# Tensor-engine schedule of the gate projections: a two-half first gate, later turns and projections, warm-up transposes, and matching ACT and DVE orders

A Trainium2 kernel in raw Bass, reviewed for correctness before it was run.

## The reference

~~~python
import numpy as np
import jax
import jax.numpy as jnp
def _softmax(x, axis=-1):
    return jax.nn.softmax(x, axis=axis)
def _gelu(x):
    return jax.nn.gelu(x, approximate=True)
def _silu(x):
    return jax.nn.silu(x)
def _sigmoid(x):
    return jax.nn.sigmoid(x)
def _layernorm(x, axis=-1, eps=1e-05):
    m = jnp.mean(x, axis=axis, keepdims=True)
    v = jnp.var(x, axis=axis, keepdims=True)
    return (x - m) / jnp.sqrt(v + eps)
def _scatter_add(tgt, idx, src, axis=0):
    return tgt.at[idx].add(src)
def _segment_sum(src, seg, n):
    return jax.ops.segment_sum(src, seg, n)
kernel_name = 'mk_lm_tower_d1_tok_ids2048_r4_a5365d'
def setup_inputs(seed: int=0):
    np.random.seed(seed)
    _w = jnp.asarray
    def _rec_inputs():
        import jax
        import jax.numpy as jnp
        _rk = jax.random.key(seed)
        x = jax.random.randint(jax.random.fold_in(_rk, 1), (2, 1024), 0, 12096, jnp.int32)
        return x
    x = _rec_inputs()
    def _L0_tok_setup():
        import jax, jax.numpy as jnp
        import numpy as np
        ADDED_TOKENS_OFFSET = 8000
        VQGAN_START = 8000
        VQGAN_END = 12096
        IMAGE_TOKEN_OFFSET = 8000
        VOCAB = 8000
        VQ_VOCAB = 4096
        EMBED_DIM = 512
        VQ_DIM = 64
        B, S = (8, 1024)
        key = jax.random.key(seed)
        k1, k2, k3, k4 = jax.random.split(key, 4)
        x = jax.random.randint(k1, (B, S), 0, VQGAN_END, dtype=jnp.int64 if jax.config.jax_enable_x64 else jnp.int32)
        tok_emb = jax.random.normal(k2, (VOCAB, EMBED_DIM), dtype=jnp.float32) * 0.02
        codebook = jax.random.normal(k3, (VQ_VOCAB, VQ_DIM), dtype=jnp.float32) * 0.02
        proj_w = jax.random.normal(k4, (EMBED_DIM, VQ_DIM), dtype=jnp.float32) * 0.02
        return {'x': x, 'tok_emb': tok_emb, 'codebook': codebook, 'proj_w': proj_w}
    _L0_tok_all = _L0_tok_setup()
    _L0_tok_in = {k: v for k, v in _L0_tok_all.items() if k in ('tok_emb', 'codebook', 'proj_w')}
    del _L0_tok_all
    def _L0_attn_setup():
        import jax, jax.numpy as jnp
        import numpy as np
        C_GATE = 8.0
        key = jax.random.key(seed)
        k1, k2, k3 = jax.random.split(key, 3)
        bsz, seqlen, emb_dim, head_dim = (4, 1024, 512, 128)
        x = jax.random.normal(k1, (bsz, seqlen, emb_dim), dtype=jnp.float32)
        W_in = jax.random.normal(k2, (2 * emb_dim, emb_dim), dtype=jnp.float32) * emb_dim ** (-0.5)
        a_param = jax.random.normal(k3, (head_dim,), dtype=jnp.float32)
        return {'x': x, 'W_in': W_in, 'a_param': a_param}
    _L0_attn_all = _L0_attn_setup()
    _L0_attn_in = {k: v for k, v in _L0_attn_all.items() if k in ('W_in', 'a_param')}
    del _L0_attn_all
    def _L0_ffn_setup():
        import jax, jax.numpy as jnp
        import numpy as np
        B, S, H = (4, 512, 512)
        E = 8
        F = H // E
        TOPK = 2
        LORA_R = 16
        LORA_SCALE = 1.0
        key = jax.random.key(seed)
        ks = jax.random.split(key, 7)
        x = jax.random.normal(ks[0], (B, S, H), dtype=jnp.float32)
        G = jax.random.normal(ks[1], (H, E), dtype=jnp.float32)
        gate_w = jax.random.normal(ks[2], (E, F, H), dtype=jnp.float32) * np.float32(np.sqrt(2.0 / H))
        up_w = jax.random.normal(ks[3], (E, F, H), dtype=jnp.float32) * np.float32(np.sqrt(2.0 / H))
        down_w = jax.random.normal(ks[4], (E, H, F), dtype=jnp.float32) * np.float32(np.sqrt(2.0 / F))
        lora_A = jax.random.normal(ks[5], (E, LORA_R, H), dtype=jnp.float32) * np.float32(np.sqrt(2.0 / H))
        lora_B = jax.random.normal(ks[6], (E, H, LORA_R), dtype=jnp.float32) * np.float32(np.sqrt(2.0 / LORA_R))
        return {'x': x, 'G': G, 'gate_w': gate_w, 'up_w': up_w, 'down_w': down_w, 'lora_A': lora_A, 'lora_B': lora_B}
    _L0_ffn_all = _L0_ffn_setup()
    _L0_ffn_in = {k: v for k, v in _L0_ffn_all.items() if k in ('G', 'gate_w', 'up_w', 'down_w', 'lora_A', 'lora_B')}
    del _L0_ffn_all
    return {'x': x, 'L0_tok_tok_emb': _L0_tok_in['tok_emb'], 'L0_tok_codebook': _L0_tok_in['codebook'], 'L0_tok_proj_w': _L0_tok_in['proj_w'], 'L0_attn_W_in': _L0_attn_in['W_in'], 'L0_attn_a_param': _L0_attn_in['a_param'], 'L0_ffn_G': _L0_ffn_in['G'], 'L0_ffn_gate_w': _L0_ffn_in['gate_w'], 'L0_ffn_up_w': _L0_ffn_in['up_w'], 'L0_ffn_down_w': _L0_ffn_in['down_w'], 'L0_ffn_lora_A': _L0_ffn_in['lora_A'], 'L0_ffn_lora_B': _L0_ffn_in['lora_B']}
def reference(x, L0_tok_tok_emb, L0_tok_codebook, L0_tok_proj_w, L0_attn_W_in, L0_attn_a_param, L0_ffn_G, L0_ffn_gate_w, L0_ffn_up_w, L0_ffn_down_w, L0_ffn_lora_A, L0_ffn_lora_B):
    import jax
    import jax.numpy as jnp
    def _L0_tok_ref(x, tok_emb, codebook, proj_w):
        import jax, jax.numpy as jnp
        import numpy as np
        ADDED_TOKENS_OFFSET = 8000
        VQGAN_START = 8000
        VQGAN_END = 12096
        IMAGE_TOKEN_OFFSET = 8000
        VOCAB = 8000
        VQ_VOCAB = 4096
        EMBED_DIM = 512
        VQ_DIM = 64
        B, S = (8, 1024)
        text_mask = (x >= 0) & (x < ADDED_TOKENS_OFFSET)
        image_mask = (x >= VQGAN_START) & (x < VQGAN_END)
        text_tokens = jnp.where(text_mask, x, 0)
        image_tokens = jnp.maximum(jnp.where(image_mask, x, 0) - IMAGE_TOKEN_OFFSET, 0)
        text_embeddings = tok_emb[text_tokens]
        image_latents = codebook[image_tokens]
        image_embeddings = jnp.einsum('bsq,dq->bsd', image_latents, proj_w)
        out = jnp.where(text_mask[..., None], text_embeddings, jnp.where(image_mask[..., None], image_embeddings, 0.0))
        return out
    def _L0_attn_ref(x, W_in, a_param):
        import jax, jax.numpy as jnp
        import numpy as np
        C_GATE = 8.0
        bsz, seqlen, emb_dim = x.shape
        head_dim = a_param.shape[0]
        nb_heads = emb_dim // head_dim
        gates = jnp.einsum('bse,fe->bsf', x, W_in)
        gate_x = jax.nn.sigmoid(gates[..., :emb_dim])
        gate_a = jax.nn.sigmoid(gates[..., emb_dim:])
        a_full = jnp.tile(jax.nn.softplus(a_param), nb_heads)
        log_a = -C_GATE * gate_a * a_full
        a = jnp.exp(log_a)
        multiplier = jnp.sqrt(1.0 - jnp.exp(2.0 * log_a))
        b = multiplier * gate_x * x
        def combine(c1, c2):
            a1, b1 = c1
            a2, b2 = c2
            return (a1 * a2, a2 * b1 + b2)
        _, h = jax.lax.associative_scan(combine, (a, b), axis=1)
        return h
    def _L0_ffn_ref(x, G, gate_w, up_w, down_w, lora_A, lora_B):
        import jax, jax.numpy as jnp
        import numpy as np
        B, S, H = (4, 512, 512)
        E = 8
        F = H // E
        TOPK = 2
        LORA_R = 16
        LORA_SCALE = 1.0
        scores = jax.nn.softmax(jnp.einsum('bsh,he->bse', x, G), axis=-1)
        value, indices = jax.lax.top_k(scores, TOPK)
        onehot = jax.nn.one_hot(indices, E, dtype=value.dtype)
        w = jnp.einsum('bsk,bske->bse', value, onehot)
        gate = jax.nn.silu(jnp.einsum('bsh,efh->bsef', x, gate_w))
        up = jnp.einsum('bsh,efh->bsef', x, up_w)
        gated = gate * up
        out = jnp.einsum('bsef,bse,ehf->bsh', gated, w, down_w)
        lr = jnp.einsum('bsh,erh->bser', x, lora_A)
        out = out + LORA_SCALE * jnp.einsum('bser,bse,ehr->bsh', lr, w, lora_B)
        return out
    h = _L0_tok_ref(x, L0_tok_tok_emb, L0_tok_codebook, L0_tok_proj_w)
    h = h + _L0_attn_ref(_layernorm(h, axis=-1), L0_attn_W_in, L0_attn_a_param)
    h = h + _L0_ffn_ref(_layernorm(h, axis=-1), L0_ffn_G, L0_ffn_gate_w, L0_ffn_up_w, L0_ffn_down_w, L0_ffn_lora_A, L0_ffn_lora_B)
    return h
_drawn_inputs = setup_inputs
def setup_inputs(seed=0):
    import zlib
    import numpy as np
    out = dict(_drawn_inputs(seed))
    spreads = {}
    factors = {}
    for name, (base, spread) in spreads.items():
        noise = np.random.default_rng([zlib.crc32(name.encode()), seed]).standard_normal(out[name].shape)
        drawn = base * np.exp(spread * noise) if base else spread * noise
        out[name] = jnp.asarray(drawn.astype(out[name].dtype))
    for name, factor in factors.items():
        out[name] = (out[name] * factor).astype(out[name].dtype)
    return out
~~~

## The kernel before

This version passed the check below.

Parts that the change does not touch are left out, as marked.

~~~python
from contextlib import ExitStack
import concourse.bass as bass
from concourse import mybir
F32 = mybir.dt.float32
F32R = mybir.dt.float32r
I32 = mybir.dt.int32
ALU = mybir.AluOpType
ACT = mybir.ActivationFunctionType
X = mybir.AxisListType.X
P = 128
T = 2048
SEQ = 1024
D = 512
BT = 512
NB = T // BT
TT = BT // P
KC = D // P
E = 8
F = 64
R = 16
Q = 64
VOCAB = 8000
VQ = 4096
EPS = 1e-5
GC = KC + 1
LORA = KC
ORDER = (0, 1, 2, LORA, 3)
FW = 4096 + 512 + GC * D
PIECE = 1024
OUT_OF_RANGE = 1 << 20
ROUTE = 21
def tower_program(nc, ids, tok_emb, codebook, proj, w_in, a_param, router, w_ffn,
                  identity, selector, rank, out):
    ctx = ExitStack()
    with ctx:
        def sb(name, shape, dt=F32):
            return ctx.enter_context(nc.sbuf_tensor(name, shape, dt))
        def sem(name):
            return ctx.enter_context(nc.semaphore(name))
        hidden = sb("hidden", [P, T // P, D])
        latents = sb("latents", [P, 2, TT, Q])
        latent_parts = sb("latent_parts", [P, TT, 2 * Q], F32R)
        latent_T = sb("latent_T", [P, BT], F32R)
        proj_hi = sb("proj_hi", [P, D], F32R)
        proj_lo = sb("proj_lo", [P, D], F32R)
        win_hi = sb("win_hi", [P, 2 * KC, KC, P], F32R)
        win_lo = sb("win_lo", [P, 2 * KC, KC, P], F32R)
        ffn_hi = sb("ffn_hi", [P, FW], F32R)
        ffn_lo = sb("ffn_lo", [P, FW], F32R)
        router_raw = sb("router_raw", [P, KC, E])
        router_w = sb("router_w", [P, KC * 2 * E + P], F32R)
        select = sb("select", [2 * E, GC, P], F32R)
        ident = sb("ident", [P, P])
        rank_sb = sb("rank_sb", [P, TT, E])
        xg_hi = sb("xg_hi", [P, GC, BT], F32R)
        xg_lo = sb("xg_lo", [P, GC, BT], F32R)
        x2_hi = sb("x2_hi", [P, KC, BT], F32R)
        x2_lo = sb("x2_lo", [P, KC, BT], F32R)
        chan = sb("chan", [P, KC, BT])
        decay = sb("decay", [P, KC, BT])
        mix = sb("mix", [P, KC, BT])
        normed = sb("normed", [P, 2, D])
        prod = sb("prod", [P, 3, BT])
        carry = sb("carry", [P, KC, 1])
        keep = sb("keep", [P, NB, KC])
# ... lines 66 to 83 left out
        proj_raw = chan[:, 0, :]
        select_raw = normed[:, :, :].rearrange("p a b -> p (a b)")[0:2 * E, 0:GC * P]
        router_hi_lo = router_w[:, 0:KC * 2 * E].rearrange("p (k e) -> p k e", k=KC)
        ring = [ctx.enter_context(nc.psum_tensor(f"ring{n}", [P, BT], F32)) for n in range(4)]
        turn = [ctx.enter_context(nc.psum_tensor(f"turn{n}", [P, D], F32)) for n in range(2)]
        rows = [ctx.enter_context(nc.psum_tensor(f"rows{n}", [P, D], F32)) for n in range(2)]
# ... lines 90 to 117 left out
        latent_T_ready = sem("latent_T_ready")
        x1_hi_ready = sem("x1_hi_ready")
        x2_hi_ready = sem("x2_hi_ready")
        tanh_done = sem("tanh_done")
# ... lines 122 to 139 left out
        normed2 = sem("normed2")
        x1_lo_ready = sem("x1_lo_ready")
        x2_lo_ready = sem("x2_lo_ready")
        gated = sem("gated")
# ... lines 144 to 161 left out
        GU, LA, DN = 0, 4096, 4096 + 512
        SCALE_A, SCALE_A2 = 10, 11
        WIN_DVE = 4
        FFN_DVE = 5
        ROWS_IN = 16 * TT
        def piece(n):
            return slice(n * PIECE, (n + 1) * PIECE)
        win_stage = [decay[:, 0:2, :], decay[:, 2:4, :], mix[:, 0:2, :], mix[:, 2:4, :]]
        ffn_stage = [chan[:, 2:4, :], prod[:, 0:2, :]]
# ... lines 171 to 173 left out
        def x1_buffers(b):
            return (x2_hi, x2_lo) if isinstance(b, int) and b == 0 else (xg_hi, xg_lo)
        def win_raw(m):
            return (decay, mix)[m // 4][:, m % 4, :]
        def win_part(w, m):
            return w[:, m, :, :].rearrange("p k f -> p (k f)")
        def gu(w, c, g, k):
            at = GU + ((2 * c + g) * KC + k) * P
            return w[:, at:at + P]
        def register_wait_ends(eng):
            eng.sem_inc(wait_carrier, 1)
# ... lines 185 to 191 left out
                sp.dma_start(win_stage[n].rearrange("p c t -> p (c t)"),
                             w_in[:, piece(n)]).then_inc(win_in[n], 16)
                if n == 0:
                    sp.dma_start(router_raw[:, :, :], router).then_inc(small_in, 16)
                    sp.dma_start(select_raw, selector).then_inc(small_in, 16)
                    sp.dma_start(rank_sb[:, :, :], rank).then_inc(small_in, 16)
            sp.wait_ge(text_in_0[1], ROWS_IN // 2)
            for n in range(FW // PIECE):
                if n == 6:
                    sp.wait_ge(ffn_lo_dve, 2)
                sp.dma_start(ffn_stage[n], w_ffn[:, piece(n)]).then_inc(ffn_in[n], 16)
            with sp.Fori(0, T // P) as t:
                sp.wait_ge(finished, t + 1)
                sp.dma_start(out[t], hidden[:, t, :]).then_inc(stored, 16)
            sp.wait_ge(stored, 16 * (T // P))
        @block.tensor
        def _(pe):
            def split_product(acc, w_hi, w_lo, x_hi, x_lo, first, last):
                pe.matmul(acc, w_hi, x_hi, start=first, stop=False)
                pe.matmul(acc, w_hi, x_lo, start=False, stop=False)
                return pe.matmul(acc, w_lo, x_hi, start=False, stop=last)
            def turn_latents(b):
                pe.wait_ge(latents_split, 2 * (b + 2))
                for j in range(TT):
                    mm = pe.transpose(turn[1][:, j * P:(j + 1) * P],
                                      latent_parts[:, j, :].bitcast(F32), ident[:, :])
                mm.then_inc(latents_turned, 1)
            def project(b, j):
                pe.wait_ge(latent_T_ready, j // 2 + 1 if isinstance(b, int) and b == 0 else b + 2)
                for t in (j, j + 1):
                    if t >= 2:
                        pe.wait_ge(embedded, TT * b + t - 1)
                    lhs = latent_T[:, t * P:(t + 1) * P]
                    pe.matmul(rows[t % 2][:, :], lhs, proj_hi[:, :], start=True, stop=False)
                    pe.matmul(rows[t % 2][:, :], lhs, proj_lo[:, :], start=False, stop=True)\
                        .then_inc(proj_done, 1)
            def turn_normed(b, j, bank, normed_sem, done):
                pe.wait_ge(normed_sem, TT * b + j + 1)
                for c in range(KC):
                    mm = pe.transpose(turn[bank][:, c * P:(c + 1) * P],
                                      normed[:, j % 2, c * P:(c + 1) * P], ident[:, :])
                mm.then_inc(done, 1)
            def turn_1(b, j):
                if j >= 2:
                    pe.wait_ge(x1_lo_ready, TT * b + j - 1)
                turn_normed(b, j, j % 2, normed1, x1_turned)
            def turn_2(b, j, after_latents):
                if j == 0:
                    pe.wait_ge(mixed, TT * (b + 1))
                elif j == 1 and after_latents:
                    pe.wait_ge(latent_T_ready, b + 4)
                elif j >= 2:
                    pe.wait_ge(x2_lo_ready, TT * b + j - 1)
                turn_normed(b, j, j % 2, normed2, x2_turned)
            def turn_back(b, j):
                for t in (j, j + 1):
                    if t == 0:
                        pe.wait_ge(scanned, KC * (b + 1))
                    elif t >= 2:
                        pe.wait_ge(mixed, TT * b + t - 1)
                    for c in range(KC):
                        mm = pe.transpose(turn[(t + 1) % 2][:, c * P:(c + 1) * P],
                                          chan[:, c, t * P:(t + 1) * P], ident[:, :])
                    mm.then_inc(scan_turned, 1)
            def gate(b, m):
                x_hi, x_lo = x1_buffers(b)
                acc = ring[m % 4][:, :]
                if isinstance(b, int) and b == 0:
                    pe.wait_ge(win_hi_ready, m + 1)
                    if m < WIN_DVE:
                        pe.wait_ge(win_lo_dve, m + 1)
                    else:
                        pe.wait_ge(win_lo_pool, m - WIN_DVE + 1)
                if m >= 4:
                    pe.wait_ge(tanh_done, 2 * KC * b + m - 3)
                if m == 0:
                    pe.wait_ge(x1_hi_ready, TT * (b + 1))
                for k in range(KC):
                    pe.matmul(acc, win_hi[:, m, k, :], x_hi[:, k, :], start=(k == 0), stop=False)
                    pe.matmul(acc, win_lo[:, m, k, :], x_hi[:, k, :], start=False, stop=False)
                if m == 0:
                    pe.wait_ge(x1_lo_ready, TT * (b + 1))
                for k in range(KC):
                    mm = pe.matmul(acc, win_hi[:, m, k, :], x_lo[:, k, :],
                                   start=False, stop=(k == KC - 1))
                mm.then_inc(gate_done, 1)
            def gates(b, embed_next):
                gate(b, 0)
                gate(b, 1)
                gate(b, 2)
                turn_back(b - 1, 0)
                gate(b, 3)
                turn_back(b - 1, 2)
                gate(b, 4)
                if embed_next:
                    pe.wait_ge(mixed, TT * b - 1)
                    turn_latents(b + 1)
                gate(b, 5)
                turn_2(b - 1, 0, embed_next)
                turn_2(b - 1, 1, embed_next)
                gate(b, 6)
                turn_2(b - 1, 2, embed_next)
                turn_2(b - 1, 3, embed_next)
                if embed_next:
                    project(b + 1, 0)
                gate(b, 7)
                if embed_next:
                    project(b + 1, 2)
            def expert(b, c, g, bank):
                for k in range(KC):
                    mm = split_product(ring[bank][:, :], gu(ffn_hi, c, g, k), gu(ffn_lo, c, g, k),
                                       x2_hi[:, k, :], x2_lo[:, k, :], k == 0, k == KC - 1)
                mm.then_inc(expert_done, 1)
            def spread(bank, c):
                pe.matmul(ring[bank][:, :], select[:, c, :], weights_T,
                          start=True, stop=True).then_inc(spread_done, 1)
            def router_logits(b, after_gates):
                if after_gates:
                    pe.wait_ge(tanh_done, 2 * KC * (b + 1) + 5)
                pe.wait_ge(x2_hi_ready, TT * (b + 1))
                for k in range(KC):
                    pe.matmul(ring[0][:, :], router_w[:, k * 2 * E:k * 2 * E + P], x2_hi[:, k, :],
                              start=(k == 0), stop=False)
                pe.wait_ge(x2_lo_ready, TT * (b + 1))
                for k in range(KC):
                    mm = pe.matmul(ring[0][:, :], router_w[:, k * 2 * E:k * 2 * E + P],
                                   x2_lo[:, k, :], start=False, stop=(k == KC - 1))
                mm.then_inc(logits_done, 1)
            def experts(b, after_gates):
                def gate_read(m):
# ... lines 322 to 327 left out
                for j in range(TT):
                    mm = pe.transpose(turn[0][:, j * 2 * E:(j + 1) * 2 * E],
                                      logits_T[:, j * P:(j + 1) * P], ident[0:2 * E, 0:2 * E])
                mm.then_inc(logits_turned, 1)
                gate_read(6)
                expert(b, 0, 1, 2)
# ... lines 334 to 338 left out
                for j in range(TT):
                    mm = pe.transpose(turn[1][0:2 * E, j * P:(j + 1) * P],
                                      route_w[:, j, :].bitcast(F32), ident[:, :])
                mm.then_inc(weights_turned, 1)
                pe.wait_ge(gate_used, KC * b + 1)
                expert(b, 2, 0, 1)
# ... lines 345 to 350 left out
                spread(0, 1)
                pe.wait_ge(weighted, GC * b + 1)
                expert(b, 3, 0, 2)
                pe.wait_ge(gate_used, KC * b + 3)
                expert(b, 3, 1, 1)
                pe.wait_ge(up_used, KC * b + 3)
                spread(3, 2)
                pe.wait_ge(weighted, GC * b + 2)
                for k in range(KC):
                    la = slice(LA + k * P, LA + (k + 1) * P)
                    mm = split_product(ring[0][:, :], ffn_hi[:, la], ffn_lo[:, la],
                                       x2_hi[:, k, :], x2_lo[:, k, :], k == 0, k == KC - 1)
                mm.then_inc(lora_done, 1)
                pe.wait_ge(gate_used, KC * b + 4)
                spread(2, LORA)
                pe.wait_ge(up_used, KC * b + 4)
                spread(1, 3)
            def down_part(b, j, first, last):
                for n in range(first, last):
                    c = ORDER[n]
                    if j == 0:
                        pe.wait_ge(prod_lo_ready, GC * b + n + 1)
                    dn = slice(DN + c * D, DN + (c + 1) * D)
                    mm = split_product(rows[j % 2][:, :], xg_hi[:, c, j * P:(j + 1) * P],
                                       xg_lo[:, c, j * P:(j + 1) * P],
                                       ffn_hi[:, dn], ffn_lo[:, dn], n == 0, n == GC - 1)
                if last == GC:
                    mm.then_inc(down_done, 1)
            def down(b, turn_1_next, turn_last):
                for j in (0, 1):
                    if turn_1_next:
                        pe.wait_ge(embedded, TT * (b + 2) + j + 3)
                    down_part(b, j, 0, GC - 1)
                    if turn_last:
                        turn_back(b + 1, 2 * j)
                for j in (0, 1):
                    down_part(b, j, GC - 1, GC)
                if turn_1_next:
                    turn_1(b + 2, 0)
                    turn_1(b + 2, 1)
                if turn_last:
                    turn_2(b + 1, 0, False)
                    turn_2(b + 1, 1, False)
                pe.wait_ge(finished, TT * b + 1)
                down_part(b, 2, 0, GC)
                if turn_1_next:
                    turn_1(b + 2, 2)
                if turn_last:
                    turn_2(b + 1, 2, False)
                    turn_2(b + 1, 3, False)
                pe.wait_ge(finished, TT * b + 2)
                down_part(b, 3, 0, GC)
                if turn_1_next:
                    turn_1(b + 2, 3)
            pe.wait_ge(ident_in, 16)
            for h in range(2):
                pe.wait_ge(latents_split, 2 * (h + 1))
                for j in (2 * h, 2 * h + 1):
                    mm = pe.transpose(turn[h][:, j * P:(j + 1) * P],
                                      latent_parts[:, j, :].bitcast(F32), ident[:, :])
                mm.then_inc(latents_turned, 1)
                if h == 0:
                    pe.wait_ge(proj_hi_ready, 1)
                    pe.wait_ge(small_lo_ready, 1)
                project(0, 2 * h)
            for j in range(TT):
                turn_1(0, j)
            gate(0, 0)
            turn_latents(1)
            gate(0, 1)
            project(1, 0)
            gate(0, 2)
            project(1, 2)
            gate(0, 3)
            gate(0, 4)
            turn_1(1, 0)
            gate(0, 5)
            turn_1(1, 1)
            turn_1(1, 2)
            gate(0, 6)
            turn_1(1, 3)
            gate(0, 7)
            pe.wait_ge(ffn_hi_ready, FW // PIECE)
            pe.wait_ge(ffn_lo_dve, FFN_DVE)
            pe.wait_ge(ffn_lo_pool, FW // PIECE - FFN_DVE)
            pe.wait_ge(small_lo_ready, 2)
            pe.wait_ge(select_ready, 1)
            with pe.Fori(0, NB - 2) as i:
                gates(i + 1, True)
                router_logits(i, True)
                experts(i, True)
                down(i, True, False)
            gates(NB - 1, False)
            router_logits(NB - 2, True)
            experts(NB - 2, True)
            down(NB - 2, False, True)
            router_logits(NB - 1, False)
            experts(NB - 1, False)
            down(NB - 1, False, False)
        @block.scalar
        def _(act):
            def high_x(b, j, bank, turned, x_hi, ready):
                act.wait_ge(turned, TT * b + j + 1)
                act.activation(x_hi[:, 0:KC, j * P:(j + 1) * P],
                               turn[bank][:, :].rearrange("p (c t) -> p c t", c=KC),
                               ACT.Copy).then_inc(ready, 1)
            def high_1(b, j):
                high_x(b, j, j % 2, x1_turned, x1_buffers(b)[0], x1_hi_ready)
            def high_2(b, j):
                high_x(b, j, j % 2, x2_turned, x2_hi, x2_hi_ready)
            def copy_latents(b):
                act.wait_ge(latents_turned, b + 2)
                act.activation(latent_T[:, :], turn[1][:, :], ACT.Copy).then_inc(latent_T_ready, 1)
            def copy_latents_0(h):
                act.wait_ge(latents_turned, h + 1)
                half = slice(h * BT // 2, (h + 1) * BT // 2)
                act.activation(latent_T[:, half], turn[h][:, half], ACT.Copy)\
                    .then_inc(latent_T_ready, 1)
            def gate_tanh(b, m):
                if not (isinstance(b, int) and b == 0):
                    act.wait_ge(scanned, KC * (b - 1) + m // 2 + 1)
                act.wait_ge(gate_done, 2 * KC * b + m + 1)
                act.activation((decay if m % 2 else mix)[:, m // 2, :], ring[m % 4][:, :],
                               ACT.Tanh, scale=0.5).then_inc(tanh_done, 1)
            def decays(b, c):
                act.wait_ge(tanh_done, 2 * KC * b + 2 * c + 2)
                act.wait_ge(gated, KC * b + c + 1)
                act.activation(mix[:, c, :], decay[:, c, :], ACT.Exp,
                               bias=ap_sb[:, SCALE_A2:SCALE_A2 + 1],
                               scale=ap_sb[:, SCALE_A2:SCALE_A2 + 1]).then_inc(exp_done, 1)
                act.activation(decay[:, c, :], decay[:, c, :], ACT.Exp,
                               bias=ap_sb[:, SCALE_A:SCALE_A + 1],
                               scale=ap_sb[:, SCALE_A:SCALE_A + 1]).then_inc(exp_done, 1)
            def roots(b):
                for c in range(KC):
                    act.wait_ge(clamped, KC * b + c + 1)
                    act.activation(mix[:, c, :], mix[:, c, :], ACT.Sqrt, bias=quarter[:, 0:1],
                                   scale=-0.25).then_inc(mix_ready, 1)
            def gates(b, embed_next):
                for m in range(4):
                    gate_tanh(b, m)
                decays(b, 0)
                gate_tanh(b, 4)
                if embed_next:
                    copy_latents(b + 1)
                gate_tanh(b, 5)
                high_2(b - 1, 0)
                high_2(b - 1, 1)
                decays(b, 1)
                gate_tanh(b, 6)
                high_2(b - 1, 2)
                high_2(b - 1, 3)
                gate_tanh(b, 7)
                decays(b, 2)
            def silu(b, c):
                act.wait_ge(expert_done, 2 * KC * b + 2 * c + 1)
                if c == 3:
                    act.wait_ge(prod_lo_ready, GC * b + 1)
                act.activation(prod[:, c % 3, :], ring[(1, 3, 1, 2)[c]][:, :],
                               ACT.Tanh, scale=0.5).then_inc(silu_tanh, 1)
            def high_prod(b, n):
                c = ORDER[n]
                act.wait_ge(weighted, GC * b + n + 1)
                act.activation(xg_hi[:, c, :], prod[:, c % 3, :], ACT.Copy)\
                    .then_inc(prod_hi_ready, 1)
            def experts(b, recur_next):
                act.wait_ge(logits_done, b + 1)
                act.activation(logits_T, ring[0][0:2 * E, :], ACT.Copy)\
                    .then_inc(logits_copied, 1)
                if recur_next:
                    decays(b + 1, KC - 1)
                silu(b, 0)
                act.wait_ge(routed, ROUTE * b + 3)
                act.activation(route[:, 1, :, :], route[:, 0, :, :], ACT.Exp)\
# ... lines 525 to 530 left out
                high_prod(b, 0)
                if recur_next:
                    roots(b + 1)
                high_prod(b, 1)
                silu(b, 3)
                high_prod(b, 2)
                act.wait_ge(lora_done, b + 1)
                act.wait_ge(prod_lo_ready, GC * b + 2)
                act.activation(prod[:, LORA % 3, :], ring[0][:, :], ACT.Copy)\
                    .then_inc(lora_copied, 1)
                high_prod(b, 3)
                high_prod(b, 4)
            def high_win(m):
                act.wait_ge(win_in[m // 2], 16)
                act.activation(win_part(win_hi, m), win_raw(m), ACT.Copy)\
                    .then_inc(win_hi_ready, 1)
            def high_ffn(n):
# ... lines 548 to 551 left out
            act.dma_start(proj_raw, proj).then_inc(proj_in, 16)
            act.dma_start(ident[:, :], identity).then_inc(ident_in, 16)
            act.wait_ge(soft_dve, 2)
            act.activation(ap_sb[:, 3:4], ap_sb[:, 2:3], ACT.Exp).then_inc(soft_act, 1)
# ... lines 556 to 581 left out
            act.wait_ge(win_lo_pool, 2 * KC - WIN_DVE)
            gate_tanh(0, 0)
            copy_latents(1)
            high_ffn(4)
            gate_tanh(0, 1)
            high_ffn(5)
            gate_tanh(0, 2)
            high_ffn(6)
            gate_tanh(0, 3)
            decays(0, 0)
            gate_tanh(0, 4)
            high_1(1, 0)
            gate_tanh(0, 5)
            high_1(1, 1)
            high_1(1, 2)
            decays(0, 1)
            gate_tanh(0, 6)
            high_1(1, 3)
            decays(0, 2)
            gate_tanh(0, 7)
            decays(0, 3)
            roots(0)
            with act.Fori(0, NB - 2) as i:
                gates(i + 1, True)
                experts(i, True)
                for j in range(TT):
                    high_1(i + 2, j)
            gates(NB - 1, False)
            experts(NB - 2, True)
            for j in range(TT):
                high_2(NB - 1, j)
            experts(NB - 1, False)
        @block.vector
        def _(dve):
# ... lines 616 to 640 left out
            def normalise(b, j, moments, rstd, done):
                dve.tensor_scalar(normed[:, j % 2, :], hidden[:, TT * b + j, :],
                                  moments[:, j, 0:1], rstd[:, j, :], ALU.subtract, ALU.mult)\
                    .then_inc(done, 1)
            def low_x(b, j, bank, x_hi, x_lo, hi_ready, done):
                dve.wait_ge(hi_ready, TT * b + j + 1)
                tok = slice(j * P, (j + 1) * P)
                dve.tensor_tensor(x_lo[:, 0:KC, tok],
                                  turn[bank][:, :].rearrange("p (c t) -> p c t", c=KC),
                                  x_hi[:, 0:KC, tok].bitcast(F32), ALU.subtract)\
                    .then_inc(done, 1)
            def norm_1(b, j):
# ... lines 653 to 660 left out
            def low_1(b, j):
                low_x(b, j, j % 2, *x1_buffers(b), x1_hi_ready, x1_lo_ready)
            def norm_2(b, j):
                if j == 0:
# ... lines 665 to 675 left out
            def clamp(b, c):
                dve.wait_ge(exp_done, 2 * (KC * b + c) + 1)
                dve.tensor_scalar(mix[:, c, :], mix[:, c, :], 1.0, None, ALU.min)\
                    .then_inc(clamped, 1)
            def recur(b, c):
                dve.wait_ge(mix_ready, KC * b + c + 1)
                dve.tensor_tensor(chan[:, c, :], chan[:, c, :], mix[:, c, :], ALU.mult)\
# ... lines 683 to 693 left out
            def route_steps(b, first, last):
# ... lines 695 to 721 left out
                for at, src, chosen in ((7, 2, 4), (13, 5, 6)):
# ... lines 723 to 730 left out
                    if step(at + 3):
                        dve.tensor_reduce(one[4], rt[3], X, ALU.max).then_inc(routed, 1)
                    if step(at + 4):
                        dve.tensor_tensor(rt[chosen], rt[3], over(4), ALU.is_equal)\
                            .then_inc(routed, 1)
                    if at == 7 and step(12):
                        dve.scalar_tensor_tensor(rt[5], rt[4], -2.0, rt[2], ALU.mult, ALU.add)\
                            .then_inc(routed, 1)
# ... lines 739 to 748 left out
            def silu_up(b, c):
                gate_bank, up_bank = ((1, 2), (3, 0), (1, 3), (2, 1))[c]
                slot = prod[:, c % 3, :]
                dve.wait_ge(silu_tanh, KC * b + c + 1)
                dve.scalar_tensor_tensor(slot, slot, 1.0, ring[gate_bank][:, :],
                                         ALU.add, ALU.mult).then_inc(gate_used, 1)
                dve.wait_ge(gate_used, KC * b + c + 1)
                dve.wait_ge(expert_done, 2 * KC * b + 2 * c + 2)
                dve.tensor_tensor(slot, slot, ring[up_bank][:, :], ALU.mult).then_inc(up_used, 1)
            def weigh(b, n):
                c = ORDER[n]
                slot = prod[:, c % 3, :]
                if c == LORA:
                    dve.wait_ge(lora_copied, b + 1)
                else:
                    dve.wait_ge(up_used, KC * b + c + 1)
                dve.wait_ge(spread_done, GC * b + n + 1)
                dve.tensor_tensor(slot, slot, ring[(2, 0, 3, 2, 1)[n]][:, :], ALU.mult)\
                    .then_inc(weighted, 1)
            def finish(b, j):
# ... lines 769 to 771 left out
            def low_win(m):
                dve.wait_ge(win_hi_ready, m + 1)
                dve.tensor_tensor(win_part(win_lo, m), win_raw(m),
                                  win_part(win_hi, m).bitcast(F32), ALU.subtract)\
                    .then_inc(win_lo_dve, 1)
            def low_ffn(n):
# ... lines 778 to 826 left out
            def split_latents_0(h):
                at, raw = slice(2 * h, 2 * h + 2), latents[:, 0, 2 * h:2 * h + 2, :]
                dve.wait_ge(latents_in_0[h], ROWS_IN // 2)
                dve.tensor_copy(latent_parts[:, at, 0:Q], raw).then_inc(latents_split, 1)
                dve.wait_ge(latents_split, 2 * h + 1)
                dve.tensor_tensor(latent_parts[:, at, Q:2 * Q], raw,
                                  latent_parts[:, at, 0:Q].bitcast(F32), ALU.subtract)\
                    .then_inc(latents_split, 1)
            split_latents_0(0)
# ... lines 836 to 856 left out
            for b in range(NB):
                if (b + 1) * BT % SEQ == 0:
                    dve.memset(keep[:, b, :], 0.0).then_inc(zeroed, 1)
            dve.memset(carry[:, :, :], 0.0).then_inc(carried, 1)
# ... lines 861 to 881 left out
            for c in range(KC):
                recur(0, c)
            def gates(b, embed_next):
                mix_in(b - 1, 0)
                mix_in(b - 1, 2)
# ... lines 887 to 894 left out
                gate_x(b, 2)
                low_2(b - 1, 2)
                low_2(b - 1, 3)
                if embed_next:
                    embed(b + 1, 0)
                gate_x(b, 3)
                for c in range(KC - 1):
                    clamp(b, c)
                if embed_next:
                    embed(b + 1, 2)
            def experts(b, recur_next):
                route_steps(b, 1, 3)
                if recur_next:
                    clamp(b + 1, KC - 1)
                silu_up(b, 0)
                route_steps(b, 4, ROUTE)
                silu_up(b, 1)
                weigh(b, 0)
                silu_up(b, 2)
                weigh(b, 1)
                if recur_next:
                    recur(b + 1, 0)
                    recur(b + 1, 1)
                silu_up(b, 3)
                weigh(b, 2)
                if recur_next:
                    recur(b + 1, 2)
                weigh(b, 3)
                weigh(b, 4)
                if recur_next:
                    recur(b + 1, 3)
            with dve.Fori(0, NB - 2) as i:
                gates(i + 1, True)
                experts(i, True)
                norm_1(i + 2, 0)
                norm_1(i + 2, 1)
                finish(i, 0)
                finish(i, 1)
                norm_1(i + 2, 2)
                low_1(i + 2, 0)
                norm_1(i + 2, 3)
                low_1(i + 2, 1)
                finish(i, 2)
                low_1(i + 2, 2)
                finish(i, 3)
                low_1(i + 2, 3)
            gates(NB - 1, False)
            experts(NB - 2, True)
            mix_in(NB - 1, 0)
            mix_in(NB - 1, 2)
            norm_2(NB - 1, 0)
            norm_2(NB - 1, 1)
# ... lines 947 to 955 left out
            finish(NB - 2, 3)
            experts(NB - 1, False)
            for j in range(TT):
                finish(NB - 1, j)
        @block.gpsimd
        def _(pool):
            def gather(b, idx, table, rows_of, dst, done, tiles=range(TT)):
                if b > 1:
                    pool.wait_ge(done, ROWS_IN * (b - 1))
                for j in tiles:
                    t = TT * b + j
                    pool.indirect_dma_start(
                        out=dst(j), out_offset=None, in_=table,
                        in_offset=bass.IndirectOffsetOnAxis(ap=idx[:, t:t + 1], axis=0),
                        bounds_check=rows_of - 1, oob_is_err=False).then_inc(done, 16)
            def gather_text(b, done=text_in, tiles=range(TT)):
                gather(b, text_idx, tok_emb, VOCAB, lambda j: hidden[:, TT * b + j, :], done, tiles)
# ... lines 973 to 993 left out
            def whole_x(b, c):
                x_hi, x_lo = x1_buffers(b)
                if c == 0:
                    pool.wait_ge(x1_lo_ready, TT * (b + 1))
                    if not (isinstance(b, int) and b == 0):
                        pool.wait_ge(scan_turned, TT * b)
                pool.tensor_tensor(chan[:, c, :], x_hi[:, c, :].bitcast(F32),
                                   x_lo[:, c, :].bitcast(F32), ALU.add).then_inc(x1_ready, 1)
            def gates(b):
                whole_x(b, 0)
# ... lines 1004 to 1006 left out
                whole_x(b, 3)
            def experts(b, embed_next):
                if embed_next:
                    inverse_std(b + 2, moments1, rstd1, stats1_done, rstd1_ready, 2 * (b + 3))
                for n, c in enumerate(ORDER):
                    pool.wait_ge(prod_hi_ready, GC * b + n + 1)
                    pool.tensor_tensor(xg_lo[:, c, :], prod[:, c % 3, :],
                                       xg_hi[:, c, :].bitcast(F32), ALU.subtract)\
                        .then_inc(prod_lo_ready, 1)
            def low_win(m):
                pool.wait_ge(win_hi_ready, m + 1)
                pool.tensor_tensor(win_part(win_lo, m), win_raw(m),
                                   win_part(win_hi, m).bitcast(F32), ALU.subtract)\
                    .then_inc(win_lo_pool, 1)
            def low_ffn(n):
# ... lines 1022 to 1070 left out
            gates(NB - 1)
            experts(NB - 2, False)
            inverse_std(NB - 1, moments2, rstd2, stats2_done, rstd2_ready, 2 * (NB - 1))
            experts(NB - 1, False)
def kernel(x, L0_tok_tok_emb, L0_tok_codebook, L0_tok_proj_w, L0_attn_W_in, L0_attn_a_param,
           L0_ffn_G, L0_ffn_gate_w, L0_ffn_up_w, L0_ffn_down_w, L0_ffn_lora_A, L0_ffn_lora_B):
# ... lines 1077 to 1081 left out
    w_in = chunks(L0_attn_W_in).reshape(P, 2, KC, KC * P).transpose(0, 2, 1, 3)
    gate, up = (chunks(np.asarray(w).reshape(E * F, D)) for w in (L0_ffn_gate_w, L0_ffn_up_w))
    lora_a = chunks(np.asarray(L0_ffn_lora_A).reshape(E * R, D))
    down = np.asarray(L0_ffn_down_w).transpose(0, 2, 1).reshape(KC, P, D).transpose(1, 0, 2)
    lora_b = np.asarray(L0_ffn_lora_B).transpose(0, 2, 1).reshape(P, D)
    proj = np.asarray(L0_tok_proj_w).T
    selector = np.zeros((2 * E, GC, P), np.float32)
    for r in range(P):
        for half in range(2):
# ... lines 1091 to 1093 left out
    arrays = {
# ... lines 1095 to 1100 left out
        "router": np.asarray(L0_ffn_G).reshape(KC, P, E).transpose(1, 0, 2),
        "w_ffn": np.concatenate([np.stack([gate, up], 2).reshape(P, -1), lora_a.reshape(P, -1),
                                 down.reshape(P, -1), lora_b], 1),
        "identity": np.eye(P, dtype=np.float32),
        "selector": selector,
        "rank": np.broadcast_to(np.arange(E, 0, -1, dtype=np.float32), (P, TT, E)),
    }
    nc = bacc.Bacc("TRN2", target_bir_lowering=False, num_devices=1)
    args = {}
    for name, a in arrays.items():
        arrays[name] = a = np.ascontiguousarray(a)
        args[name] = nc.dram_tensor(name, a.shape, mybir.dt.from_np(a.dtype),
                                    kind="ExternalInput").ap()
    out = nc.dram_tensor("out", (T // P, P, D), F32, kind="ExternalOutput").ap()
# ... lines 1115 to 1118 left out
~~~

## The change

The change aims to keep TensorE dense. The first gate matmul of a block runs in two token halves, so it can start once half of the normalised activations are split. Transposes and embedding projections that wait on other engines move later behind ready gate matmuls, and idle prologue stretches are filled with dummy transposes. ScalarE and VectorE orders are rearranged to follow: tanh reads free banks sooner, and the recurrence finishes before the last expert weightings, so the final block can be turned back earlier.

~~~diff
--- before.py
+++ after.py
@@ -209,8 +209,11 @@
             def split_product(acc, w_hi, w_lo, x_hi, x_lo, first, last):
                 pe.matmul(acc, w_hi, x_hi, start=first, stop=False)
                 pe.matmul(acc, w_hi, x_lo, start=False, stop=False)
                 return pe.matmul(acc, w_lo, x_hi, start=False, stop=last)
+            def keep_warm(n):
+                for _ in range(n):
+                    pe.transpose(ring[3][:, 0:P], ident[:, :], ident[:, :])
             def turn_latents(b):
                 pe.wait_ge(latents_split, 2 * (b + 2))
                 for j in range(TT):
                     mm = pe.transpose(turn[1][:, j * P:(j + 1) * P],
@@ -254,50 +257,44 @@
                                           chan[:, c, t * P:(t + 1) * P], ident[:, :])
                     mm.then_inc(scan_turned, 1)
             def gate(b, m):
                 x_hi, x_lo = x1_buffers(b)
-                acc = ring[m % 4][:, :]
                 if isinstance(b, int) and b == 0:
                     pe.wait_ge(win_hi_ready, m + 1)
                     if m < WIN_DVE:
                         pe.wait_ge(win_lo_dve, m + 1)
                     else:
                         pe.wait_ge(win_lo_pool, m - WIN_DVE + 1)
                 if m >= 4:
                     pe.wait_ge(tanh_done, 2 * KC * b + m - 3)
-                if m == 0:
-                    pe.wait_ge(x1_hi_ready, TT * (b + 1))
-                for k in range(KC):
-                    pe.matmul(acc, win_hi[:, m, k, :], x_hi[:, k, :], start=(k == 0), stop=False)
-                    pe.matmul(acc, win_lo[:, m, k, :], x_hi[:, k, :], start=False, stop=False)
-                if m == 0:
-                    pe.wait_ge(x1_lo_ready, TT * (b + 1))
-                for k in range(KC):
-                    mm = pe.matmul(acc, win_hi[:, m, k, :], x_lo[:, k, :],
-                                   start=False, stop=(k == KC - 1))
+                parts = 1 if m else 2
+                for h in range(parts):
+                    if m == 0:
+                        pe.wait_ge(x1_lo_ready, TT * b + (h + 1) * TT // 2)
+                    at = slice(h * BT // parts, (h + 1) * BT // parts)
+                    for k in range(KC):
+                        mm = split_product(ring[m % 4][:, at], win_hi[:, m, k, :],
+                                           win_lo[:, m, k, :], x_hi[:, k, at], x_lo[:, k, at],
+                                           k == 0, k == KC - 1)
                 mm.then_inc(gate_done, 1)
             def gates(b, embed_next):
-                gate(b, 0)
-                gate(b, 1)
-                gate(b, 2)
+                for m in range(4):
+                    gate(b, m)
                 turn_back(b - 1, 0)
-                gate(b, 3)
+                gate(b, 4)
                 turn_back(b - 1, 2)
-                gate(b, 4)
+                gate(b, 5)
                 if embed_next:
                     pe.wait_ge(mixed, TT * b - 1)
                     turn_latents(b + 1)
-                gate(b, 5)
+                gate(b, 6)
                 turn_2(b - 1, 0, embed_next)
                 turn_2(b - 1, 1, embed_next)
-                gate(b, 6)
+                gate(b, 7)
                 turn_2(b - 1, 2, embed_next)
                 turn_2(b - 1, 3, embed_next)
                 if embed_next:
                     project(b + 1, 0)
-                gate(b, 7)
-                if embed_next:
-                    project(b + 1, 2)
             def expert(b, c, g, bank):
                 for k in range(KC):
                     mm = split_product(ring[bank][:, :], gu(ffn_hi, c, g, k), gu(ffn_lo, c, g, k),
                                        x2_hi[:, k, :], x2_lo[:, k, :], k == 0, k == KC - 1)
@@ -379,13 +376,13 @@
             def down(b, turn_1_next, turn_last):
                 for j in (0, 1):
                     if turn_1_next:
                         pe.wait_ge(embedded, TT * (b + 2) + j + 3)
-                    down_part(b, j, 0, GC - 1)
+                    down_part(b, j, 0, 3)
                     if turn_last:
                         turn_back(b + 1, 2 * j)
                 for j in (0, 1):
-                    down_part(b, j, GC - 1, GC)
+                    down_part(b, j, 3, GC)
                 if turn_1_next:
                     turn_1(b + 2, 0)
                     turn_1(b + 2, 1)
                 if turn_last:
@@ -412,10 +409,15 @@
                 if h == 0:
                     pe.wait_ge(proj_hi_ready, 1)
                     pe.wait_ge(small_lo_ready, 1)
                 project(0, 2 * h)
-            for j in range(TT):
-                turn_1(0, j)
+            keep_warm(24)
+            turn_1(0, 0)
+            turn_1(0, 1)
+            keep_warm(4)
+            turn_1(0, 2)
+            turn_1(0, 3)
+            keep_warm(8)
             gate(0, 0)
             turn_latents(1)
             gate(0, 1)
             project(1, 0)
@@ -437,8 +439,9 @@
             pe.wait_ge(select_ready, 1)
             with pe.Fori(0, NB - 2) as i:
                 gates(i + 1, True)
                 router_logits(i, True)
+                project(i + 2, 2)
                 experts(i, True)
                 down(i, True, False)
             gates(NB - 1, False)
             router_logits(NB - 2, True)
@@ -488,20 +491,20 @@
                                    scale=-0.25).then_inc(mix_ready, 1)
             def gates(b, embed_next):
                 for m in range(4):
                     gate_tanh(b, m)
+                gate_tanh(b, 4)
                 decays(b, 0)
-                gate_tanh(b, 4)
+                gate_tanh(b, 5)
                 if embed_next:
                     copy_latents(b + 1)
-                gate_tanh(b, 5)
+                decays(b, 1)
+                gate_tanh(b, 6)
                 high_2(b - 1, 0)
                 high_2(b - 1, 1)
-                decays(b, 1)
-                gate_tanh(b, 6)
+                gate_tanh(b, 7)
                 high_2(b - 1, 2)
                 high_2(b - 1, 3)
-                gate_tanh(b, 7)
                 decays(b, 2)
             def silu(b, c):
                 act.wait_ge(expert_done, 2 * KC * b + 2 * c + 1)
                 if c == 3:
@@ -912,18 +915,16 @@
                 weigh(b, 0)
                 silu_up(b, 2)
                 weigh(b, 1)
                 if recur_next:
-                    recur(b + 1, 0)
-                    recur(b + 1, 1)
+                    for c in range(3):
+                        recur(b + 1, c)
                 silu_up(b, 3)
                 weigh(b, 2)
                 if recur_next:
-                    recur(b + 1, 2)
+                    recur(b + 1, 3)
                 weigh(b, 3)
                 weigh(b, 4)
-                if recur_next:
-                    recur(b + 1, 3)
             with dve.Fori(0, NB - 2) as i:
                 gates(i + 1, True)
                 experts(i, True)
                 norm_1(i + 2, 0)
~~~

## The check

The check is the build for the chip, then a run in the instruction-level simulator with its race detector on. The run must end, and the outputs must be finite and agree with the reference within bounds. The ways it can end:

A. it passes
B. a data race: two accesses to the same memory (SBUF, PSUM or DRAM) that nothing orders, a PSUM bank conflict among them
C. a semaphore race: a wait that different increments can meet, or an increment or clear that is not ordered with a wait and can change what the wait sees
D. deadlock or hang: instructions wait on each other for ever, whether the build finds the cycle, the simulator stops, or the run times out
E. NaN or inf turns up in an output or on the way
F. wrong values: finite, but they differ from the reference by more than the check allows
G. a read of memory that was never written or still holds another tile's data, or an access out of bounds
H. the build refuses the kernel: no space, an operand or instruction that the hardware rules do not allow, or a check of the builder such as low-precision accumulation
I. the chip stops the program with an error

## The review, before the run

**First gate in halves.** `gate(b, 0)` drops its `x1_hi_ready` wait and keeps `x1_lo_ready >= TT*b + 2`, then `+ 4`.
- `low_x` waits for `hi_ready` `TT*b + j + 1` before it increments, so the low count implies that the ACT write is done. Pool's `whole_x` already relies on this.
- DVE emits `low_1` in order j = 0..3. Columns 0:256 are tokens j = 0, 1, so the early half never touches the columns that ACT and DVE are still writing.
- The second half's `start=True` clears the written-bits of all of `ring[0]` but keeps the data. The first half's group has already closed, so nothing more accumulates there.
- `ring[0]` is free. `down_part(b, 0, ..)` still waits on all five `prod_lo_ready` counts, which come after every `weigh` and the LoRA copy.

**Warm-up transposes.** `keep_warm` writes `ring[3][:, 0:P]` after `ident_in` and increments nothing. No visible code reads that bank before `gate(0, 3)` restarts it, on the same engine.

**Projection moved behind the router.**
- `project(i + 2, 2)` waits for `embedded` `4(i+2)+1` and `+2`. `embed(i+2, 0)` supplies them, after `low_2(i, 3)` and with no need of the moved work.
- `router_logits(i)` needs only the x2 counts and `tanh_done`, so DVE stopping in `embed(i+2, 2)` closes no cycle.
- `down(i)` waits for `embedded` `+3` and `+4` before it reuses `rows[0]` and `rows[1]`.
- `latent_T` is overwritten only after the next `turn_latents`, which follows this projection in PE order.
- The two loop trips cover blocks 2 and 3. The last `gates` has no projection.

**Turn banks.**
- `turn_back(b-1, 0)` follows `gate(b, 0)`, whose second half proves that `low_1` has read both banks.
- `turn_latents` waits for `mixed` `4b-1`, so `turn[1]` has been read.
- `turn_2(.., 1)` waits for `latent_T_ready` `b+3`, which is `copy_latents(b+1)`, since block 0 adds two.

**ACT order.**
- `gate_tanh` still runs m = 0..7, so the `tanh_done` thresholds keep their meaning. PE issues gate 6 before turns 0 and 1, and gate 7 before turns 2 and 3, matching ACT.
- `decays(b, 0)` after tanh 4 is safe. Gate 4 follows only `turn_back(b-1, 0)`, which needs scans of an earlier pass.

**Least trusted place.** `decays(b, 1)` now precedes `high_2(b-1, 0)` and waits for `gated` `4b+2`, which is `gate_x(b, 1)`. That call is in the omitted lines of DVE `gates`. Were it behind `low_2(b-1, 0)`, DVE would wait for `high_2` while ACT waited for `gate_x`, which is a deadlock.

The eight omitted lines fit four `norm_2`, two `low_2` and two `gate_x` calls. `gate_x(b, 1)` should need only an early tanh and `whole_x`, so the natural place is before `low_2(b-1, 0)`, as with the visible `gate_x(b, 2)` ahead of `low_2(b-1, 2)`. This is likely but not shown.

**Recurrence order.** `recur` still runs c = 0..3. `roots(b+1)` follows `high_prod(b, 0)`, which needs only `weigh(b, 0)`. `silu(b, 3)` follows `high_prod(b, 1)`, and `weigh(b, 1)` precedes the recurs, so there is no cycle.

**Down split 3/2.** All five waits remain for j = 0. The two open groups are in different banks. `turn_1(b+2, 0)` still follows the finished reads of `xg` tokens 0 and 1. In the tail, `turn_back(b+1, 2)` needs `mix_in(NB-1, 0)`, which DVE reaches after `weigh(b, 4)`. That needs spreads already issued and the ACT copy, not later PE work.

**Numerics.** The same three products are summed in another order, so only rounding changes.

Chances: A 0.83, B 0.04, C 0.01, D 0.08, E 0.005, F 0.02, G 0.01, H 0.005, I 0.00

Forecast: A

## The result

The version failed with a data race.

~~~text
PsumBankConflict: PSUM bank conflict (core 0): PE WRITE(ring3) and the earlier Activation READ(ring3) both use PSUM bank 3, partitions 0-31, and nothing orders them: the earlier instruction is Activation instruction #48 and engine PE is only synchronized with Activation instructions through #45. Two engines may not access one 2048-byte PSUM bank within the same 32-partition quadrant at the same time, reads included and whether or not their bytes overlap (here partitions 0-127 on Activation and 0-127 on PE): the bank is one single-ported RAM per partition and the hardware does not arbitrate. On trn2 the NEFF runs to completion and NRT reports TRAINIUM_NC_ERROR_TYPE_PSUM_COLLISION (NRT_EXEC_COMPLETED_WITH_ERR, code 1004), a colliding read can return corrupted data and a colliding Activation or DVE write is mostly dropped; measured for every pairing of a PE write, an Activation read or write and a DVE read or write in one block, clean across quadrants and across banks. Order the two with a semaphore wait, or put them on different banks. (neuron-cc's scheduler fences such pairs, in a pass concourse does not run; Tile serializes the accesses to each PSUM bank.)
Prior Instruction I-1565 : ACT Activation wait:S[gate_done]>=8 out=[dt.float32@decay_set+1536:[[2048, 128], [1, 512]]] in=[dt.float32@ring3_set:[[512, 128], [1, 512]], 0, 0.5, 0] func=ActivationFunctionType.Tanh  update:S[tanh_done]++1
Current Instruction I-412 :  PE Matmult out=[dt.float32@ring3_set:[[512, 128], [1, 512]]] in=[dt.float32r@xg_hi_set:[[2560, 128], [1, 512]], dt.float32r@win_hi_set+1536:[[4096, 128], [1, 128]]] start_tensor_calc=True stop_tensor_calc=False tile_size=(128, 128) tile_position=(0, 0) 
~~~

## The repair

A later version passed the same check. Against the failing version:

~~~diff
--- before.py
+++ after.py
@@ -260,18 +260,20 @@
                 x_hi, x_lo = x1_buffers(b)
                 if isinstance(b, int) and b == 0:
                     pe.wait_ge(win_hi_ready, m + 1)
                     if m < WIN_DVE:
                         pe.wait_ge(win_lo_dve, m + 1)
                     else:
                         pe.wait_ge(win_lo_pool, m - WIN_DVE + 1)
                 if m >= 4:
                     pe.wait_ge(tanh_done, 2 * KC * b + m - 3)
+                elif not (isinstance(b, int) and b == 0):
+                    pe.wait_ge(tanh_done, 2 * KC * (b - 1) + m + 5)
                 parts = 1 if m else 2
                 for h in range(parts):
                     if m == 0:
                         pe.wait_ge(x1_lo_ready, TT * b + (h + 1) * TT // 2)
                     at = slice(h * BT // parts, (h + 1) * BT // parts)
                     for k in range(KC):
                         mm = split_product(ring[m % 4][:, at], win_hi[:, m, k, :],
                                            win_lo[:, m, k, :], x_hi[:, k, at], x_lo[:, k, at],
                                            k == 0, k == KC - 1)
~~~

## Why

The fault is a lost ordering on PSUM bank `ring[3]` between block 0's last gate and block 1's fourth gate.

The two instructions can be read off the message. The Activation reads `ring3`, waits for `gate_done` >= 8 and writes `decay` at offset 1536, which is c = 3. That is `gate_tanh(0, 7)`, since 7 % 4 = 3 and 7 // 2 = 3. The matmul reads `xg_hi` and `win_hi` at 1536 = 3 * KC * P, with `start_tensor_calc=True`. That is the first matmul of a `gate(b, 3)`. Block 0 uses `x2_hi`, so b is not 0. The count below shows that it is block 1, the first trip of PE's loop.

`gate` contains `if m >= 4: pe.wait_ge(tanh_done, 2 * KC * b + m - 3)`. This protects gates 4 to 7 from the tanh of gates 0 to 3 in the same block. For m < 4 nothing says that the previous block's tanh has left the bank. That protection was indirect.

Before the change, `gate(b, 3)` stood behind `turn_back(b - 1, 0)`, which at t = 0 waits `scanned >= KC * b`. In block 1 that is 4, all four scans of block 0. `recur(0, c)` waits on `mix_ready`, which ACT raises in `roots(0)`, and `roots(0)` stands after `gate_tanh(0, 7)` in ACT order. The wait therefore proved that `ring[3]` had been read.

The change runs `for m in range(4): gate(b, m)` first and only then `turn_back(b - 1, 0)`. The strongest relevant wait left before `gate(1, 3)` is `x1_lo_ready >= 8`. Through `low_1(1, 3)` it proves `high_1(1, 3)`. ACT's prologue order is `gate_tanh(0, 6)`, `high_1(1, 3)`, `decays(0, 2)` with two activations, then `gate_tanh(0, 7)`. If `high_1(1, 3)` is #45, the two exponentials are #46 and #47 and the tanh is #48. These are the message's "through #45" and "#48".

The same order explains why gates 0 to 2 were safe in block 1. The first half of `gate(1, 0)` waits `x1_lo_ready >= 6`, which proves `high_1(1, 1)` and so `gate_tanh(0, 5)`. The second half proves `gate_tanh(0, 6)`. Those cover `ring[0]`, `ring[1]` and `ring[2]`.

Later blocks differ. `experts(i)` uses the ring between `gates(i+1)` and `gates(i+2)`, and a visible `gate_read(6)` call stands there. `down(i)` waits on all five `prod_lo_ready` counts. Their safety rests partly on omitted lines.

The repair adds, for m < 4 and every block except 0, `pe.wait_ge(tanh_done, 2 * KC * (b - 1) + m + 5)`. For b = 1 and m = 3 that is 8, the increment of `gate_tanh(0, 7)`, the last reader of the bank. This is a cure: the wait is on the read itself. ACT does not need block b's gates to finish the previous block's tanh, so it adds no cycle, and the repaired version passed. By the count above, the waits for m = 0 to 2 in block 1 only state what `x1_lo_ready` already proves.

The repair leaves the other parts of the change alone: the two-half first gate, `keep_warm`, the moved `project`, the split of `down_part`, and the ACT and DVE reorderings. The version with them passed, so none of them needed altering. Dropping `x1_hi_ready` did not cause this either, since that wait proves no more than `high_1(1, 3)`.

The evidence does not settle whether the read and the write overlapped in simulated time. The message says only that nothing orders them.

## On a chip

It could do harm on a chip: the PSUM page of the Trainium skill says that a TensorE write and a ScalarE read on one bank and quadrant at the same time raise a collision error, that colliding reads mostly return wrong data, and that the hardware does not stall; the tool message also names the collision error, says that a colliding read can return corrupted data and that the hardware does not arbitrate. From the code, a matmul that started before the tanh had read the bank would also replace block 0's gate values. Whether the timing would bring this about was not run.

## The review in hindsight

Among the ring banks, the review asked who last used the bank before a later block's gates for one only: "`ring[0]` is free. `down_part(b, 0, ..)` still waits on all five `prod_lo_ready` counts". That argument needs a `down` before the gates. Block 1, the first trip, follows the prologue and has none, so its ring banks were last read by `gate_tanh(0, 4)` to `gate_tanh(0, 7)`.

For `ring[3]` the review checked `keep_warm` against `gate(0, 3)` and stopped there. It said that "the `tanh_done` thresholds keep their meaning", but in `gate` those thresholds stand only under `if m >= 4`. It even noted what `turn_back(b-1, 0)` waits for, but used that only to look for a deadlock.

The visible code was enough to point at the fault. The diff moves `gate(b, 3)` ahead of `turn_back(b - 1, 0)`, whose `scanned` wait was the only proof of `gate_tanh(0, 7)`. The ACT prologue lists `high_1(1, 3)` before `gate_tanh(0, 7)`, so `x1_lo_ready` cannot stand in for it. The place named as least trusted, the order of `gate_x(b, 1)`, did not fail.

## What to carry to other kernels

When work is moved ahead of a wait on the same engine, list everything that wait proved transitively, not only the data it names. For each PSUM bank that the moved instruction writes, find the last access, read or write, by another engine and the wait that covers it. Do this separately for the first loop trip, where the prologue takes the place of the previous trip. A direct wait on the reader's own semaphore, as in the repair here, does not depend on where the engine's other waits stand, but its threshold must be checked again whenever the reader's order changes or another reader is added.
